# A change to a kernel

A Trainium2 kernel in Tile. Each change is traced through the code before it is run; then its result is given, and at the end why.

## The inputs

The reference program's inputs, by name, type and shape:

~~~text
x: float32 [1, 2048, 256]
ctx_1024: float32 [1, 1601, 256]
mask_Bx1xSxS2_bf0: bool [1, 1, 2048, 1601]
g_xattn: float32 [2]
g_ffn: float32 [2]
L0_xattn_wq_w: float32 [256, 256]
L0_xattn_wq_b: float32 [256]
L0_xattn_wk_w: float32 [256, 256]
L0_xattn_wk_b: float32 [256]
L0_xattn_wv_w: float32 [256, 256]
L0_xattn_wv_b: float32 [256]
L0_xattn_wo_w: float32 [256, 256]
L0_xattn_wo_b: float32 [256]
L0_xattn_ln_g: float32 [256]
L0_xattn_ln_b: float32 [256]
L0_ffn_w_gate: int32 [768, 256]
L0_ffn_w_up: int32 [768, 256]
L0_ffn_w_down: int32 [256, 768]
L1_xattn_Wq: float32 [256, 256]
L1_xattn_bq: float32 [256]
L1_xattn_Wk: float32 [256, 256]
L1_xattn_bk: float32 [256]
L1_xattn_Wv: float32 [256, 256]
L1_xattn_bv: float32 [256]
L1_xattn_Wo: float32 [256, 256]
L1_xattn_bo: float32 [256]
L1_ffn_gate_w: float32 [64, 256]
L1_ffn_gate_bias: float32 [64]
L1_ffn_Wg: float32 [64, 176, 256]
L1_ffn_Wu: float32 [64, 176, 256]
L1_ffn_Wd: float32 [64, 256, 176]
L1_ffn_Sg: float32 [352, 256]
L1_ffn_Su: float32 [352, 256]
L1_ffn_Sd: float32 [256, 352]
~~~

## The kernel

This version passes the check below. Parts that the changes do not touch are left out, as marked.

~~~python
from contextlib import ExitStack
import concourse.bass as bass
import concourse.tile as tile
from concourse import mybir
from concourse._compat import with_exitstack
F32 = mybir.dt.float32
I32 = mybir.dt.int32
U32 = mybir.dt.uint32
U8 = mybir.dt.uint8
AF = mybir.ActivationFunctionType
ALU = mybir.AluOpType
AX = mybir.AxisListType
PSUM = bass.MemoryType.PSUM
DRAM = bass.MemoryType.DRAM
P = 128
T = 2048
NK = 1601
D = 256
H = 16
HD = 16
TB = 512
NTB = T // TB
NQ = 4
KT = [(i * P, min(P, NK - i * P)) for i in range((NK + P - 1) // P)]
# ... lines 25 to 28 left out
E = 64
NG = 8
TOPG = 4
I = 176
SI = 2 * I
# ... lines 34 to 45 left out
def bc(ap, axis, n):
    x = ap.unsqueeze(axis)
    shape = list(x.shape)
    shape[axis] = n
    return x.to_broadcast(shape)
@with_exitstack
def flamingo_kernel(ctx: ExitStack, tc: tile.TileContext, a: dict, out: bass.AP):
    nc = tc.nc
    cp = ctx.enter_context(tc.tile_pool(name="cp", bufs=1, side="left"))
    small = ctx.enter_context(tc.tile_pool(name="small", bufs=4, side="left"))
    dram = ctx.enter_context(tc.tile_pool(name="dram", bufs=1, space=DRAM))
# ... lines 57 to 59 left out
    xres = cp.tile([P, T // P, D], F32, name="xres")
# ... lines 61 to 63 left out
    swg = cp.tile([P, 2, SI], F32, name="swg")
    swu = cp.tile([P, 2, SI], F32, name="swu")
# ... lines 66 to 78 left out
    nc.scalar.activation(th, rows[:, R_G : R_G + 4], AF.Tanh)
    def row(start, n=D):
        return rows[:, start : start + n]
    def blk(tb):
        return slice(4 * tb, 4 * tb + 4)
    def toks(tb):
        return slice(tb * TB, (tb + 1) * TB)
    def layernorm_pieces(src, dst, table=False):
        st = small.tile([P, 4, 6], F32, tag="st", name="st")
        mv = small.tile([P, 4, 2], F32, tag="mv", name="mv")
        rstd = small.tile([P, 4], F32, tag="rstd", name="rstd")
        shift = None if table else small.tile([P, 4], F32, tag="shift", name="shift")
        def spread(i0):
            for i in range(i0, i0 + 2):
                nc.vector.bn_stats(st[:, i, :], src[:, i, :])
                nc.vector.bn_aggr(mv[:, i, :], st[:, i, :])
        def apply():
            v = small.tile([P, 4], F32, tag="v", name="v")
            y = small.tile([P, 4], F32, tag="y", name="y")
            t = small.tile([P, 4], F32, tag="t", name="t")
            nc.vector.tensor_scalar(v, mv[:, :, 1], EPS, EPS, ALU.add, ALU.max)
            if table:
                nc.scalar.activation(t, v, AF.Sqrt)
                nc.vector.reciprocal(y, t)
                steps = 1
            else:
                nc.vector.tensor_scalar(t.bitcast(I32), v.bitcast(I32), 1, None, ALU.logical_shift_right)
                nc.vector.tensor_scalar(y.bitcast(I32), t.bitcast(I32), -1.0, float(0x5F3759DF), ALU.mult, ALU.add)
                steps = 3
            nc.vector.tensor_scalar(v, v, -0.5, None, ALU.mult)
            for i in range(steps):
                nc.vector.tensor_mul(t, y, y)
                nc.vector.tensor_mul(t, t, v)
                nc.vector.scalar_tensor_tensor(rstd if i == steps - 1 else y, t, 1.5, y, ALU.add, ALU.mult)
            if table:
                for i in range(4):
                    nc.vector.tensor_scalar(
                        dst[:, i, :], src[:, i, :], mv[:, i, 0:1], rstd[:, i : i + 1], ALU.subtract, ALU.mult
                    )
            else:
                nc.vector.scalar_tensor_tensor(shift, mv[:, :, 0], -1.0, rstd, ALU.mult, ALU.mult)
        def write(i0):
            for i in range(i0, i0 + 2):
# ... lines 122 to 131 stand in the diff
        for i in range(4):
            nc.tensor.transpose(ps[:, i * P : (i + 1) * P], src[:, i, k * P : (k + 1) * P], ident)
        if k == 0 and not both:
            nc.vector.tensor_copy(dst[:, k, :], ps)
        else:
            nc.scalar.copy(dst[:, k, :], ps)
    def transpose_block(src, dst, psum):
        for k in range(2):
            transpose_half(src, dst, psum, k)
    xtab = dram.tile([T + P, D], F32, name="xtab")
    lists = dram.tile([(E + 1) * T, 2], F32, name="lists")
    sums = [dram.tile([T + P, D], F32, name=f"sums{j}") for j in range(2)]
# ... lines 144 to 155 left out
    def init_lists(init):
# ... lines 157 to 161 left out
        )
        nc.gpsimd.memset(nothing, 0.0)
        nc.scalar.dma_start(
            lists.rearrange("(e n s) c -> e n (s c)", n=T // P, s=P),
            bc(empty.rearrange("e p c -> e (p c)"), 1, T // P),
        )
# ... lines 168 to 177 stand in the diff
            sc = st["sc"] = tile_([E], "sc")
            nc.vector.tensor_scalar_add(sc, away, 1.0)
            nc.vector.reciprocal(sc, sc)
            choice = st["choice"] = tile_([E], "choice")
            nc.vector.scalar_tensor_tensor(choice, sc, -1e30, bc(row(R_GB, E), 1, g), ALU.max, ALU.add)
            st["top"] = tile_([NG, 8], "top")
            st["masked"] = tile_([E], "masked")
            nc.vector.memset(st["masked"], 0.0)
        def best(i):
            for f in range(NG):
                nc.vector.max(st["top"][:, i, f, :], st["choice"][:, i, f * 8 : (f + 1) * 8])
        def groups():
            top = st["top"]
            gs = tile_([NG], "gs")
            nc.vector.tensor_add(gs, top[:, :, :, 0], top[:, :, :, 1])
            ahead = st["ahead"] = tile_([NG, NG], "ahead")
            tie = tile_([NG, NG], "tie")
            other, own = bc(gs, 2, NG), bc(gs, 3, NG)
            nc.vector.tensor_tensor(ahead, other, own, ALU.is_gt)
            nc.vector.tensor_tensor(tie, other, own, ALU.is_equal)
            nc.vector.tensor_mul(tie, tie, bc(tri, 1, g))
            nc.vector.tensor_add(ahead, ahead, tie)
        def mask():
            rank = tile_([NG], "rank")
            nc.vector.reduce_sum(rank, st["ahead"], axis=AX.X)
            nc.vector.tensor_scalar(rank, rank, float(TOPG), None, ALU.is_lt)
            emask = tile_([E], "emask")
            nc.vector.tensor_copy(emask.rearrange("p i (g e) -> p i g e", e=8), bc(rank, 3, 8))
            nc.vector.copy_predicated(st["masked"], emask.bitcast(U32), st["choice"])
        def eight():
            masked = st["masked"]
            rest = tile_([E], "rest")
            top8 = tile_([8], "top8")
            for i in range(g):
                nc.vector.max(top8[:, i, :], masked[:, i, :])
                nc.vector.match_replace(rest[:, i, :], top8[:, i, :], masked[:, i, :], SENTINEL)
            sel = taken[:, slice(n0, n0 + g), :]
            nc.vector.tensor_tensor(sel, rest, masked, ALU.not_equal)
            w = st["w"] = tile_([E], "w")
            nc.vector.tensor_mul(w, sel, st["sc"])
        def before():
            flat = taken[:, slice(n0, n0 + g), :].rearrange("p i e -> p (i e)")
            ps = psum()
            nc.tensor.matmul(ps[:, : g * E], earlier, flat, start=True, stop=True)
            nc.tensor.matmul(ps[:, g * E : 2 * g * E], ones, flat, start=True, stop=True)
            place = st["place"] = tile_([E], "place")
# ... lines 224 to 226 left out
        def places():
            place = st["place"]
            nc.vector.tensor_mul(place, place, taken[:, slice(n0, n0 + g), :])
            at = st["at"] = tile_([8], "at")
            for i in range(g):
                nc.vector.max(at[:, i, :], place[:, i, :])
            slot = st["slot"] = tile_([8], "slot", I32)
            nc.vector.tensor_scalar(slot, at, -1.0, None, ALU.add)
            pair = st["pair"] = tile_([8, 2], "pair")
            nc.gpsimd.iota(
                pair[:, :, :, 0],
                [[P, g], [0, 8]],
                base=n0 * P,
# ... lines 240 to 242 left out
        def same():
            eq = st["same"] = tile_([8, E], "same")
            nc.vector.tensor_tensor(eq, bc(st["place"], 2, 8), bc(st["at"], 3, E), ALU.is_equal)
        def own():
            nc.vector.tensor_mul(st["same"], st["same"], bc(st["w"], 2, 8))
        def sort():
            w8 = st["w8"] = tile_([8], "w8")
            nc.vector.reduce_sum(w8, st["same"], axis=AX.X)
        def weights():
            tot = tile_([], "tot")
            nc.vector.reduce_sum(tot, st["w8"], axis=AX.X)
            nc.vector.tensor_scalar_add(tot, tot, 1e-20)
# ... lines 255 to 263 stand in the diff
                    in_=st["pair"][:, i, k, :],
                    in_offset=None,
# ... lines 266 to 285 stand in the diff
        wq1 = att.tile([P, 2, NQ * P], F32, name="wq1")
        wo1 = att.tile([P, NQ, D], F32, name="wo1")
        maxpad = [att.tile([P, 4, P], F32, name=f"maxpad{i}") for i in range(2)]
        nc.gpsimd.memset(Va, 1.0)
        for m in maxpad:
            nc.gpsimd.memset(m, 0.0)
        with tc.tile_pool(name="wA", bufs=1, side="left") as wA, tc.tile_pool(
            name="psA", bufs=6, space=PSUM
        ) as psA:
# ... lines 295 to 300 left out
            def psum():
                return psA.tile([P, TB], F32, tag="ps", name="ps")
            with tc.tile_pool(name="kv", bufs=1, side="left") as kv, tc.tile_pool(
                name="psKV", bufs=1, space=PSUM
            ) as psKV:
                cT = kv.tile([P, 2, NK], F32, name="cT")
                wkv0 = kv.tile([P, 2, 2 * D], F32, name="wkv0")
                wk1 = kv.tile([P, 2, NQ * P], F32, name="wk1")
# ... lines 309 to 315 left out
                for tb in range(NTB):
                    nc.sync.dma_start(
                        xres[:, blk(tb), :], a["x"][toks(tb), :].rearrange("(n p) d -> p n d", p=P)
# ... lines 319 to 324 left out
                nc.sync.dma_start(swg, a["Sg"].rearrange("(k p) i -> p k i", p=P))
                nc.sync.dma_start(swu, a["Su"].rearrange("(k p) i -> p k i", p=P))
                for c, (i0, n) in enumerate(SCH):
                    nc.sync.dma_start(swd[:n, c, :], a["Sd"][i0 : i0 + n, :])
                for tb in range(NTB):
                    mk = kv.tile([P, 4, 1604], U8, tag="mk", name="mk", bufs=1)
                    nc.gpsimd.memset(mk[:, :, NK:1604], 0)
                    nc.gpsimd.dma_start(
                        mk[:, :, :NK], a["mask"][toks(tb), :].rearrange("(n p) s -> p n s", p=P)
# ... lines 334 to 336 left out
                    nc.vector.tensor_scalar(anym, anym, 0.0, SENTINEL, ALU.not_equal, ALU.mult)
                    nc.vector.tensor_scalar(pen[:, blk(tb)], anym, 1e10, None, ALU.mult)
                ktv = [psKV.tile([P, P], F32, name=f"ktv{h}") for h in range(2)]
                def ktv_step(t):
                    ks = KT[t][1]
                    for h in range(2):
                        nc.tensor.matmul(
                            ktv[h],
                            kv0[:ks, t, h * P : (h + 1) * P],
                            kv0[:ks, t, D + h * P : D + (h + 1) * P],
# ... lines 347 to 349 left out
                for t, (k0, ks) in enumerate(KT):
                    ps = psum()
                    for k in range(2):
                        nc.tensor.matmul(
                            ps[:ks, :], cT[:, k, k0 : k0 + ks], wkv0[:, k, :], start=(k == 0), stop=(k == 1)
                        )
                    nc.vector.tensor_add(kv0[:ks, t, :], ps[:ks, :], rows[:ks, R_BKV : R_BKV + 2 * D])
                    ps = psum()
                    for k in range(2):
                        nc.tensor.matmul(
                            ps[:ks, :D], cT[:, k, k0 : k0 + ks], wv1[:, k, :], start=(k == 0), stop=(k == 1)
                        )
                    nc.vector.tensor_add(
                        Va[:ks, t, :, :HD],
# ... lines 364 to 389 left out
            with tc.tile_pool(name="bA", bufs=2, side="left") as bA:
# ... lines 391 to 393 left out
                def project(tb):
                    qT = bA.tile([P, 2, TB], F32, tag="qT", name="qT")
                    cxT = bA.tile([P, 2, TB], F32, tag="cxT", name="cxT")
                    for h in range(2):
                        ps = psum()
                        for k in range(2):
                            nc.tensor.matmul(
                                ps,
                                wq0[:, k, h * P : (h + 1) * P],
                                xnT0[tb][:, k, :],
                                start=(k == 0),
                                stop=(k == 1),
                            )
                        nc.scalar.activation(qT[:, h, :], ps, AF.Identity, bias=bq0[:, h : h + 1])
                    for h in range(2):
                        ps = psum()
                        nc.tensor.matmul(ps, kvm[:, h, :], qT[:, h, :], start=True, stop=True)
                        nc.scalar.copy(cxT[:, h, :], ps)
                    return cxT
                def attend(tb, cxT):
                    y = bA.tile([P, 4, D], F32, tag="yA", name="yA")
                    z = bA.tile([P, 4, D], F32, tag="zA", name="zA", bufs=1)
                    for i in range(4):
# ... lines 417 to 426 left out
                        nc.vector.scalar_tensor_tensor(
                            y[:, i, :], ps[:, :D], pen[:, n : n + 1], row(R_BO0), ALU.add, ALU.add
# ... lines 429 to 431 left out
                    nc.vector.tensor_mul(z, z, bc(row(R_LNG), 1, 4))
                    nc.vector.tensor_add(z, z, bc(row(R_LNB), 1, 4))
                    nc.vector.scalar_tensor_tensor(
                        xres[:, blk(tb), :], z, th[:, 0:1], xres[:, blk(tb), :], ALU.mult, ALU.add
                    )
                def norm2(tb):
                    xn = bA.tile([P, 4, D], F32, tag="yA", name="xn2")
                    layernorm(xres[:, blk(tb), :], xn)
                    xnT = bA.tile([P, 2, TB], F32, tag="xnT", name="xnT2", bufs=3)
                    transpose_block(xn, xnT, psum)
                    return xnT
                def gate_up(xnT):
                    hT = []
                    for c in range(NHC):
                        pg, pu = psum(), psum()
                        for w, ps in ((wg, pg), (wu, pu)):
                            for k in range(2):
                                nc.tensor.matmul(
                                    ps, w[:, k, c * P : (c + 1) * P], xnT[:, k, :], start=(k == 0), stop=(k == 1)
                                )
                        s = bA.tile([P, TB], F32, tag="sA", name="sA")
                        nc.scalar.activation(s, pg, AF.Silu)
                        h = bA.tile([P, TB], F32, tag="hA", name="hA", bufs=NHC + 2)
                        nc.vector.tensor_mul(h, s, pu)
                        hT.append(h)
                    return hT
                def down(tb, hT):
                    for i in range(4):
                        ps = psum()
# ... lines 461 to 469 left out
                        nc.vector.scalar_tensor_tensor(
                            xres[:, n, :], ps[:, :D], th[:, 1:2], xres[:, n, :], ALU.mult, ALU.add
                        )
                for tb in range(NTB):
                    xn0[tb] = bA.tile([P, 4, D], F32, tag="xn0", name="xn0", bufs=3)
                    layernorm(xres[:, blk(tb), :], xn0[tb])
                    xnT0[tb] = bA.tile([P, 2, TB], F32, tag="xnT", name="xnT0", bufs=3)
                    transpose_block(xn0[tb], xnT0[tb], psum)
                    if tb > 0:
                        attend(tb - 1, project(tb - 1))
                attend(NTB - 1, project(NTB - 1))
                xnT2 = norm2(0)
                for tb in range(NTB):
                    nxt = norm2(tb + 1) if tb + 1 < NTB else None
                    down(tb, gate_up(xnT2))
                    xnT2 = nxt
        cp2 = ctx.enter_context(tc.tile_pool(name="cp2", bufs=1, side="left"))
        xnT4 = cp2.tile([P, 2, T], F32, name="xnT4")
        with tc.tile_pool(name="bB", bufs=2, side="left") as bB, tc.tile_pool(
            name="psS", bufs=3, space=PSUM
        ) as psS, tc.tile_pool(name="psM", bufs=2, space=PSUM) as psM, tc.tile_pool(
            name="psV", bufs=1, space=PSUM
        ) as psV, tc.manual_schedule(engines={nc.tensor.engine, nc.vector.engine, nc.scalar.engine, nc.sync.engine}):
            def psm():
                return psS.tile([P, TB], F32, tag="pss", name="psm")
            def pair():
                return psM.tile([P, 2, TB], F32, tag="psm2", name="psm2")
            def queries(tb, qT):
                xn = bB.tile([P, 4, D], F32, tag="xnB", name="xnB")
                xnT = bB.tile([P, 2, TB], F32, tag="xnTB", name="xnTB", bufs=1)
                def project(q):
                    ps = psm()
                    for k in range(2):
                        nc.tensor.matmul(
                            ps, wq1[:, k, q * P : (q + 1) * P], xnT[:, k, :], start=(k == 0), stop=(k == 1)
                        )
# ... lines 506 to 514 stand in the diff
                    self.q, self.qT = u % NQ, qT
                    self.pad = maxpad[u % 2]
                    self.part = bB.tile([P, 4, 4, 4], F32, tag="part", name="part")
                    self.groups = [(i, c) for i in range(4) for c in range(3)] + [None]
                def mm(self, out, i, j, k0, ks):
                    r = slice(32 * j, 32 * j + 32)
                    nc.tensor.matmul(
                        out,
                        self.qT[r, self.q, i * P : (i + 1) * P],
                        KTa[r, self.q, k0 : k0 + ks],
# ... lines 525 to 527 left out
                def half(self, j0):
                    group = self.groups[0]
                    if j0 == 2:
                        self.groups.pop(0)
                    ps = pair()
                    n = NK - 3 * TB
                    heads = slice(j0, j0 + 2)
                    def job(j):
                        if group is not None:
                            i, c = group
                            self.mm(ps[:, j - j0, :], i, j, c * TB, TB)
                        else:
                            for i in range(4):
                                self.mm(ps[:, j - j0, i * n : (i + 1) * n], i, j, 3 * TB, n)
                    def reduce():
                        if group is not None:
# ... lines 544 to 551 left out
                    return job, reduce
                def alone(self):
                    for j0 in (0, 2):
                        job, reduce = self.half(j0)
                        job(j0)
                        job(j0 + 1)
                        reduce()
                def finish(self):
                    qm = bB.tile([P, TB], F32, tag="qm", name="qm")
                    def reduce():
                        nc.vector.reduce_max(
                            self.pad.rearrange("p i (j r) -> p i j r", r=32)[:, :, :, HD], self.part, axis=AX.X
                        )
                    def turn():
                        ps = psm()
# ... lines 567 to 573 stand in the diff
                    ps = psm()
                    for i in range(4):
                        nc.tensor.matmul(
                            ps[:, 4 * i : 4 * i + 4], av[:, i * P : (i + 1) * P], sel[:, 0:P:32], start=True, stop=True
                        )
                    nc.vector.reciprocal(rec, ps[:, :16].rearrange("p (i j) -> p i j", j=4))
                wide = bB.tile([P, 4, 4, 32], F32, tag="wide", name="wide", bufs=1)
                def widen():
                    nc.scalar.copy(wide, bc(rec, 3, 32))
                def scale():
                    ps = psm()
                    for i in range(4):
                        nc.tensor.transpose(
# ... lines 587 to 593 stand in the diff
                    ps = psm()
                    for q in range(NQ):
                        nc.tensor.matmul(
                            ps[:, :D],
                            atT[:, q, i * P : (i + 1) * P],
                            wo1[:, q, :],
                            start=(q == 0),
                            stop=(q == NQ - 1),
                        )
                    nc.vector.tensor_add(t[:, i, :], ps[:, :D], row(R_BO1))
                    if i == 3:
# ... lines 605 to 611 stand in the diff
                aways[tb] = bB.tile([P, 4, E], F32, tag="away", name="away", bufs=1)
                def gate():
                    ps = psm()
                    for i in range(4):
                        n = 4 * tb + i
                        for k in range(2):
                            nc.tensor.matmul(
                                ps[:, i * E : (i + 1) * E],
                                xnT4[:, k, n * P : (n + 1) * P],
                                wgate[:, k, :],
                                start=(k == 0),
                                stop=(k == 1),
                            )
                    nc.scalar.activation(
# ... lines 626 to 652 stand in the diff
                    ps = pair()[:, 0, :]
# ... lines 654 to 660 stand in the diff
                        )
                    def add():
                        nc.vector.scalar_tensor_tensor(
                            o[0][:, i, :], ps[:, :D], th[:, 3:4], xres[:, 4 * tb + i, :], ALU.mult, ALU.add
                        )
                        if i == 3:
                            nc.sync.dma_start(sums[0][toks(tb), :].rearrange("(n p) d -> p n d", p=P), o[0])
                    return add
                return [
                    *[lambda c=c, i0=i0, n=n: up(c, i0, n) for c, (i0, n) in enumerate(SCH)],
                    lambda: None,
                    *[lambda i=i: down(i) for i in range(4)],
                ]
            def tile_table():
                st = {}
                def numbers():
                    cnt = bB.tile([P, E], F32, name="cnt", bufs=1)
                    nc.vector.tensor_sub(cnt, carry, ebase)
                    ps = psm()
                    nc.tensor.matmul(ps[:E, :P], cnt, ones, start=True, stop=True)
                    nt = st["nt"] = bB.tile([E, P], F32, name="nt", bufs=1)
                    nc.vector.tensor_scalar(nt, ps[:E, :P], 0.0, None, ALU.is_gt)
                    for j in range(1, T // S):
                        nc.vector.scalar_tensor_tensor(nt, ps[:E, :P], float(j * S * P), nt, ALU.is_gt, ALU.add)
                def experts():
                    notafter = bB.tile([E, E], F32, name="notafter", bufs=1)
                    nc.vector.tensor_add(notafter, earlier[:E, :E], ident[:E, :E])
                    ps = psm()
                    nc.tensor.matmul(ps[:, :E], st["nt"], notafter, start=True, stop=True)
                    upto = bB.tile([P, E], F32, name="upto", bufs=1)
                    nc.vector.tensor_copy(upto, ps[:, :E])
                    nc.vector.tensor_copy(count, upto[0:1, E - 1 : E])
                    done = bB.tile([P, E], F32, name="done", bufs=1)
                    nc.vector.tensor_scalar(done, upto, pidx, None, ALU.is_le)
                    te = st["te"] = bB.tile([P, 1], F32, name="te", bufs=1)
                    nc.vector.reduce_sum(te, done, axis=AX.X)
                    nc.vector.tensor_mul(done, done, upto)
                    first = bB.tile([P, 1], F32, name="first", bufs=1)
                    nc.vector.reduce_max(first, done, axis=AX.X)
                    at = bB.tile([P, 1], F32, name="at1", bufs=1)
                    nc.vector.tensor_sub(at, pidx, first)
                    nc.vector.scalar_tensor_tensor(at, te, float(T // S), at, ALU.mult, ALU.add)
                    ati = lists_at["ati"] = bB.tile([P, 1], I32, name="ati", bufs=1)
                    nc.vector.tensor_scalar(ati, at, float(E * T // S), None, ALU.min)
                    nc.vector.tensor_scalar(te, te, float(E - 1), None, ALU.min)
                def turn():
# ... lines 707 to 713 stand in the diff
                nc.gpsimd.indirect_dma_start(
                    out=got,
                    out_offset=None,
                    in_=lists.rearrange("(t s) c -> t (s c)", s=S),
                    in_offset=bass.IndirectOffsetOnAxis(ap=lists_at["ati"].bitcast(U32), axis=0),
                )
                gotv = got.rearrange("t (j p c) -> t j p c", p=P, c=2)
                def turn(j, c, dst):
                    ps = psm()
                    nc.tensor.transpose(ps[:, :P], gotv[:, j, :, c], ident)
                    nc.vector.tensor_copy(dst[:, j, :], ps[:, :P])
                return [
                    lambda j=j, c=c, dst=dst: turn(j, c, dst) for c, dst in ((0, ids), (1, rws)) for j in range(NJ)
                ]
            NU = NTB * NQ
            LEAD = 2
            qTs = {}
            def block_queries(tb):
# ... lines 732 to 753 stand in the diff
                ps = psm()
                nc.tensor.matmul(ps[:ks], KTa[r, u % NQ, k0 : k0 + ks], qms[u][r, :], start=True, stop=True)
                es[j] = bB.tile([P, TB], F32, tag="es", name="es", bufs=9)
                nc.scalar.activation(es[j][:ks], ps[:ks], AF.Exp, scale=0.25)
            pvs = {}
            def weighted(u, t, es, half):
                ks = KT[t][1]
                if t == 0 and half == 0:
                    pvs[u] = psV.tile([P, TB], F32, tag="pv", name="pv")
                cs = slice(half * TB // 2, (half + 1) * TB // 2)
                for j in range(4):
                    nc.tensor.matmul(
                        pvs[u][32 * j : 32 * j + 32, cs],
                        Va[:ks, t, 4 * (u % NQ) + j, :],
                        es[j][:ks, cs],
                        start=(t == 0 and half == 0),
                        stop=(t == NKT - 1 and half == 1),
                    )
                if t == NKT - 1 and half == 1:
                    tb, q = divmod(u, NQ)
                    if q == 0:
# ... lines 775 to 798 stand in the diff
                        if ahead is not None:
                            job, reduce = ahead.half(2 * half)
                        score(u, t, sa, es)
                        if job is not None:
                            job(2 * half + 1)
                            job(2 * half)
                            reduce()
                        score(u, t, sb, es)
# ... lines 807 to 834 stand in the diff
    bE = ctx.enter_context(tc.tile_pool(name="bE", bufs=3, side="left"))
    psX = ctx.enter_context(tc.tile_pool(name="psX", bufs=2, space=PSUM))
    psAB = ctx.enter_context(tc.tile_pool(name="psAB", bufs=2, space=PSUM))
    psC = ctx.enter_context(tc.tile_pool(name="psC", bufs=2, space=PSUM))
    psY = ctx.enter_context(tc.tile_pool(name="psY", bufs=2, space=PSUM))
    tiles = {}
# ... lines 841 to 845 left out
    def load(t):
        e = nc.sync.value_load(tes[0:1, t : t + 1], min_val=0, max_val=E - 1)
        wgu = fixed("wgu", t, 6, lambda n: wE.tile([P, 2, 2 * I], F32, name=n, bufs=1))
        for name, c0, i0, n in (("Wg", 0, 0, I), ("Wu", I, IA, I - IA), ("Wu", 2 * I - IA, 0, IA)):
            nc.sync.dma_start(
                wgu[:, :, c0 : c0 + n],
                a[name].rearrange("(k p) i -> p k i", p=P)[:, :, bass.ds(e * I + i0, n)],
# ... lines 853 to 867 left out
    def turn(t, xg):
        ps = fixed("pxt", t, 2, lambda n: psX.tile([P, 2, S], F32, tag="px", name=n))
# ... lines 870 to 875 left out
    def up(t, xT, wgu):
        pab = fixed("pab", t, 2, lambda n: psAB.tile([P, 2, S], F32, tag="pab", name=n))
        pc = fixed("pc", t, 2, lambda n: psC.tile([P, S], F32, tag="pc", name=n))
        for dst, c0, n in ((pab[:IA, 0, :], 0, IA), (pc, IA, P), (pab[:IA, 1, :], 2 * I - IA, IA)):
            for k in range(2):
                nc.tensor.matmul(dst, wgu[:, k, c0 : c0 + n], xT[:, k, :], start=(k == 0), stop=(k == 1))
# ... lines 882 to 884 left out
        nc.scalar.activation(s[:IA, 0, :], pab[:IA, 0, :], AF.Silu)
        nc.scalar.activation(s[:IC, 1, :], pc[:IC], AF.Silu)
# ... lines 887 to 889 left out
    def down(t, h, wd):
        py = fixed("py", t, 2, lambda n: psY.tile([P, NJ, D], F32, tag="py", name=n))
        for j in range(NJ):
            for c, n in enumerate((IA, I - IA)):
# ... lines 894 to 897 left out
        for j in range(NJ):
            nc.vector.tensor_scalar(y[:, j, :], py[:, j, :], rws[:, j, t : t + 1], None, ALU.mult)
            nc.gpsimd.indirect_dma_start(
                out=sums[j],
# ... lines 902 to 904 left out
                compute_op=ALU.add,
            )
    n = nc.values_load(count, min_val=0, max_val=NT)
    with tc.manual_schedule(), ExitStack() as ifs:
        ws, xgs, xTs, hs = {}, {}, {}, {}
# ... lines 910 to 921 left out
    for tb in range(NTB):
# ... lines 923 to 1019 left out
~~~

## The check

Each version is built for the chip and then run in the instruction-level simulator with its race detector on. The run must end, and the outputs must be finite and agree with the reference within bounds. A version can fail by a data race, a semaphore race, a deadlock, NaN or inf, wrong values, a read of memory that it has not written, or a refusal by the build. The simulator fills memory that was never written with NaN and refuses most reads of bytes that still belong to an earlier tile. Tile gives a tile its slot at its first write; tiles of one tag take their slots in the order in which the code first writes them, while other ready work may be reordered; a deadlock over slots is found when the kernel is built.

## Change 1, to the kernel above

~~~diff
--- before.py
+++ after.py
@@ -122,10 +122,10 @@
                 nc.scalar.activation(
                     dst[:, i, :], src[:, i, :], AF.Identity, bias=shift[:, i : i + 1], scale=rstd[:, i : i + 1]
                 )
-        pieces = [lambda: spread(0), lambda: spread(2), apply]
-        return pieces if table else [*pieces, lambda: write(0), lambda: write(2)]
+        pieces = [(1, lambda: spread(0)), (1, lambda: spread(2)), (1, apply)]
+        return pieces if table else [*pieces, (2, lambda: write(0)), (1, lambda: write(2))]
     def layernorm(src, dst):
-        for piece in layernorm_pieces(src, dst, True):
+        for _, piece in layernorm_pieces(src, dst, True):
             piece()
     def transpose_half(src, dst, psum, k, both=False):
         ps = psum()
@@ -168,10 +168,10 @@
         nc.scalar.dma_start(xtab[T:, :], nothing)
         nc.scalar.dma_start(sums[0][T:, :], nothing)
         nc.scalar.dma_start(sums[1].rearrange("(n p) d -> p n d", p=P), bc(nothing, 1, T // P + 1))
-    def route(n0, g, away, pool, psum):
+    def route(n0, g, away, pool, psum, paced):
         def tile_(shape, name, dtype=F32):
             return pool.tile(
-                [P, g, *shape], dtype, tag=name, name=name, bufs=2 if name in ("slot", "pair") else 1
+                [P, g, *shape], dtype, tag=name, name=name, bufs=2 if name in ("slot", "pair", "w8", "rec8") else 1
             )
         st = {}
         def choose():
@@ -255,9 +255,15 @@
             rec = tile_([], "rec8")
             nc.vector.reciprocal(rec, tot)
             nc.vector.tensor_scalar(rec, rec, 2.5, th[:, 3:4], ALU.mult, ALU.mult)
-            nc.vector.tensor_mul(st["pair"][:, :, :, 1], st["w8"], bc(rec, 2, 8))
-        def put(i):
-            for k in range(8):
+            st["rec"] = rec
+            if not paced:
+                nc.vector.tensor_mul(st["pair"][:, :, :, 1], st["w8"], bc(rec, 2, 8))
+        def put(i, ks):
+            for k in ks:
+                if paced:
+                    nc.scalar.activation(
+                        st["pair"][:, i, k, 1:2], st["w8"][:, i, k : k + 1], AF.Copy, scale=st["rec"][:, i : i + 1]
+                    )
                 ins = nc.gpsimd.indirect_dma_start(
                     out=lists,
                     out_offset=bass.IndirectOffsetOnAxis(ap=st["slot"][:, i, k : k + 1].bitcast(U32), axis=0),
@@ -266,20 +272,22 @@
                 )
                 tc.declare_no_dep(ins.ins, group="put", reason="slots are distinct")
                 tc.add_to_no_dep_group("put", ins.ins)
-        return [
-            choose,
-            *[lambda i=i: best(i) for i in range(g)],
-            groups,
-            mask,
-            eight,
-            before,
-            places,
-            same,
-            own,
-            sort,
-            weights,
-            *[lambda i=i: put(i) for i in range(g)],
+        main = [
+            (2, choose),
+            *[(1, lambda i=i: best(i)) for i in range(g)],
+            (1, groups),
+            (1, mask),
+            (1, eight),
+            (2, before),
+            (1, places),
+            (1, same),
+            (2, own),
+            (2, sort),
+            (2, weights),
         ]
+        if paced:
+            return main, [(2, lambda i=i, k=k: put(i, [k])) for i in range(g) for k in range(8)]
+        return main + [(1, lambda i=i: put(i, range(8))) for i in range(g)], []
     with tc.tile_pool(name="att", bufs=1, side="right") as att:
         KTa = att.tile([P, NQ, NK], F32, name="KTa")
         Va = att.tile([P, NKT, H, 32], F32, name="Va")
@@ -506,9 +514,9 @@
                     nc.scalar.activation(qT[:, q, :], ps, AF.Identity, bias=bqp[:, q : q + 1])
                 return [
                     *layernorm_pieces(xres[:, blk(tb), :], xn),
-                    lambda: transpose_half(xn, xnT, psm, 0, True),
-                    lambda: transpose_half(xn, xnT, psm, 1, True),
-                    *[lambda q=q: project(q) for q in range(NQ)],
+                    (2, lambda: transpose_half(xn, xnT, psm, 0, True)),
+                    (2, lambda: transpose_half(xn, xnT, psm, 1, True)),
+                    *[(3 if q == 0 else 2, lambda q=q: project(q)) for q in range(NQ)],
                 ]
             class Max:
                 def __init__(self, u, qT):
@@ -567,7 +575,7 @@
                         for i in range(4):
                             nc.tensor.transpose(ps[:, i * P : (i + 1) * P], self.pad[:, i, :], ident)
                         nc.vector.tensor_add(qm, self.qT[:, self.q, :], ps)
-                    return qm, [reduce, turn]
+                    return qm, [(1, reduce), (2, turn)]
             def normalise(q, av, atT):
                 rec = bB.tile([P, 4, 4], F32, tag="rec", name="rec")
                 def sums():
@@ -587,7 +595,7 @@
                             ps[:, i * P : (i + 1) * P], wide[:, i].rearrange("p j r -> p (j r)"), ident
                         )
                     nc.vector.tensor_mul(atT[:, q, :], av, ps)
-                return [sums, widen, scale]
+                return [(2, sums), (2, widen), (2, scale)]
             def finish_block(tb, atT):
                 t = bB.tile([P, 4, D], F32, tag="xnB", name="tB")
                 def project(i):
@@ -605,7 +613,7 @@
                         nc.vector.scalar_tensor_tensor(
                             xres[:, blk(tb), :], t, th[:, 2:3], xres[:, blk(tb), :], ALU.mult, ALU.add
                         )
-                return [lambda i=i: project(i) for i in range(4)]
+                return [(3 if i == 0 else 2, lambda i=i: project(i)) for i in range(4)]
             aways = {}
             def norm4(tb):
                 xn = bB.tile([P, 4, D], F32, tag="xnB", name="xn4")
@@ -626,27 +634,30 @@
                         aways[tb], ps[:, : 4 * E].rearrange("p (i e) -> p i e", e=E), AF.Exp, scale=-1.0
                     )
                     nc.sync.dma_start(xtab[toks(tb), :].rearrange("(n p) d -> p n d", p=P), xn)
+                (_, first), *rest = layernorm_pieces(xres[:, blk(tb), :], xn)
                 return [
-                    *layernorm_pieces(xres[:, blk(tb), :], xn),
-                    lambda: transpose_half(xn, xnT4[:, :, toks(tb)], psm, 0, True),
-                    lambda: transpose_half(xn, xnT4[:, :, toks(tb)], psm, 1, True),
-                    gate,
+                    (2, first),
+                    *rest,
+                    (2, lambda: transpose_half(xn, xnT4[:, :, toks(tb)], psm, 0, True)),
+                    (2, lambda: transpose_half(xn, xnT4[:, :, toks(tb)], psm, 1, True)),
+                    (3, gate),
                 ]
-            def shared(tb):
-                hs = []
+            def shared(tb, hs):
                 o = []
                 def up(c, i0, n):
-                    pg, pu = psm(), psm()
-                    for w, ps in ((swg, pg), (swu, pu)):
+                    ps = pair()
+                    for j, w in enumerate((swg, swu)):
                         for k in range(2):
                             nc.tensor.matmul(
-                                ps[:n], w[:, k, i0 : i0 + n], xnT4[:, k, toks(tb)], start=(k == 0), stop=(k == 1)
+                                ps[:n, j, :], w[:, k, i0 : i0 + n], xnT4[:, k, toks(tb)], start=(k == 0), stop=(k == 1)
                             )
-                    sg = bB.tile([P, TB], F32, tag="es", name="sS", bufs=9)
-                    h = bB.tile([P, TB], F32, tag="es", name="hS", bufs=9)
-                    nc.scalar.activation(sg[:n], pg[:n], AF.Silu)
-                    hs.append(h)
-                    return lambda: nc.vector.tensor_mul(h[:n], sg[:n], pu[:n])
+                    t = hs[:n, 3, :]
+                    nc.scalar.activation(t, ps[:n, 0, :], AF.Tanh, scale=0.5)
+                    def product():
+                        h = hs[:n, c, :]
+                        nc.vector.scalar_tensor_tensor(h, t, 1.0, ps[:n, 0, :], ALU.add, ALU.mult)
+                        nc.vector.scalar_tensor_tensor(h, h, 0.5, ps[:n, 1, :], ALU.mult, ALU.mult)
+                    return product
                 def down(i):
                     if i == 0:
                         o.append(bB.tile([P, 4, D], F32, tag="xnB", name="oS"))
@@ -654,7 +665,7 @@
                     for c, (i0, n) in enumerate(SCH):
                         nc.tensor.matmul(
                             ps[:, :D],
-                            hs[c][:n, i * P : (i + 1) * P],
+                            hs[:n, c, i * P : (i + 1) * P],
                             swd[:n, c, :],
                             start=(c == 0),
                             stop=(c == len(SCH) - 1),
@@ -707,7 +718,7 @@
                     ps = psm()
                     nc.tensor.transpose(ps[:1, :P], st["te"], ident)
                     nc.vector.tensor_copy(tes, ps[:1, :P])
-                return [numbers, experts, turn]
+                return [(1, numbers), (1, experts), (1, turn)]
             lists_at = {}
             def read_lists():
                 got = bB.tile([P, S * 2], F32, name="got", bufs=1)
@@ -732,22 +743,38 @@
                 qTs[tb] = bB.tile([P, NQ, TB], F32, tag="qTB", name="qTB")
                 return queries(tb, qTs[tb])
             qms = {}
-            for piece in block_queries(0):
+            for _, piece in block_queries(0):
                 piece()
             first = Max(0, qTs[0])
             while first.groups:
                 first.alone()
             qms[0], last = first.finish()
-            for piece in last:
+            for _, piece in last:
                 piece()
             ahead = Max(1, qTs[0])
             for _ in range(LEAD):
                 ahead.alone()
             atTs = {}
-            pieces = []
+            class Chain:
+                def __init__(self):
+                    self.pieces, self.since = [], -99
+                def add(self, pieces):
+                    if not self.pieces:
+                        self.since = slot
+                    self.pieces += pieces
+                def pop(self):
+                    if not self.pieces or slot < self.since + self.pieces[0][0]:
+                        return False
+                    self.since = slot
+                    self.pieces.pop(0)[1]()
+                    return True
+            slot = 0
+            maxima, asking, giving, puts = chains = [Chain() for _ in range(4)]
             def small_stage():
-                if pieces:
-                    pieces.pop(0)()
+                nonlocal slot
+                slot += 1
+                any(chain.pop() for chain in chains[:3])
+                puts.pop()
             def score(u, t, j, es):
                 k0, ks = KT[t]
                 r = slice(32 * j, 32 * j + 32)
@@ -775,24 +802,38 @@
                         atTs[tb] = bB.tile([P, NQ, TB], F32, tag="atT", name="atT", bufs=1)
                     av = bB.tile([P, TB], F32, tag="av", name="av")
                     nc.scalar.copy(av, pvs.pop(u))
-                    pieces.extend(normalise(q, av, atTs[tb]))
+                    giving.add(normalise(q, av, atTs[tb]))
                     if q == NQ - 1:
-                        pieces.extend(finish_block(tb, atTs[tb]) + norm4(tb))
+                        giving.add(finish_block(tb, atTs[tb]) + norm4(tb))
                         for i in range(0, 4, 2):
-                            pieces.extend(route(4 * tb + i, 2, aways[tb][:, i : i + 2, :], bB, psm))
+                            main, later = route(
+                                4 * tb + i, 2, aways[tb][:, i : i + 2, :], bB, psm, tb + 1 < NTB
+                            )
+                            giving.add(main + ([(1, lambda x=later: puts.add(x))] if later else []))
+            late = None
+            def step():
+                nonlocal late
+                rest = steps.pop(0)() if steps else None
+                if late is not None:
+                    late()
+                late = rest
+            steps = []
             before = None
             for u in range(NU):
                 tb, q = divmod(u, NQ)
                 for t in range(NKT):
-                    if t == 1 and q == NQ - 2 and tb + 1 < NTB:
-                        pieces += block_queries(tb + 1)
+                    if t == 6 and q == 1 and tb + 1 < NTB:
+                        asking.add(block_queries(tb + 1))
                     if ahead is not None and not ahead.groups:
                         qms[u + 1], last = ahead.finish()
-                        pieces = last + pieces
+                        maxima.add(last)
                         ahead = None
                         if u + 2 < NU:
-                            assert len(pieces) == 2 or (u + 2) % NQ
+                            assert not asking.pieces or (u + 2) % NQ
                             ahead = Max(u + 2, qTs[(u + 2) // NQ])
+                    if u == NU - 1 and t == 0:
+                        hs = bB.tile([P, NQ, TB], F32, tag="qTB", name="hS")
+                        steps += [step for b in range(NTB - 1) for step in shared(b, hs)]
                     es = {}
                     for half, (sa, sb) in enumerate(((3, 2), (0, 1))):
                         job = None
@@ -807,28 +848,22 @@
                         if before is not None:
                             weighted(*before, half)
                         small_stage()
+                        step()
                     before = (u, t, es)
+                assert not maxima.pieces
             for half in range(2):
                 weighted(*before, half)
-            steps = [step for tb in range(NTB) for step in shared(tb)]
-            pieces += tile_table()
-            late = None
-            def step():
-                nonlocal late
-                rest = steps.pop(0)()
-                if late is not None:
-                    late()
-                late = rest
-            between = {7: 1, 8: 1, 15: 2, 21: 1, 23: 1, 29: 2, 35: 1, 37: 1, 43: 1, 44: 1}
-            assert len(pieces) == 46
-            for n, piece in enumerate(pieces):
+            assert not asking.pieces
+            steps += shared(NTB - 1, hs)
+            between = {7: 1, 8: 1, 15: 1, 23: 1, 29: 1, 37: 1, 43: 1, 44: 1}
+            pieces = puts.pieces + giving.pieces + tile_table()
+            print(len(puts.pieces), len(giving.pieces), len(steps))
+            for n, (_, piece) in enumerate(pieces):
                 piece()
                 for _ in range(between.get(n, 0)):
                     step()
-            while steps:
+            while steps or late is not None:
                 step()
-            if late is not None:
-                late()
             for piece in read_lists():
                 piece()
     wE = ctx.enter_context(tc.tile_pool(name="wE", bufs=6, side="right"))
~~~

### Trace

**Step 1. Hunks in order.**
- Layernorm pieces become `(delay, function)` pairs; `layernorm` unpacks them.
- `route` gains `paced`; tags `w8` and `rec8` get two slots. The weight product moves into `put`, as a ScalarE `AF.Copy` with a per-partition scale. `route` now returns a main list and a later list.
- `queries`, `finish`, `normalise`, `finish_block`, `norm4` and `tile_table` carry delays.
- `shared` now uses `pair()` banks (`psM`, two slots), and `hs` rows 0 to 2 with row 3 as the tanh scratch, in place of `es` tiles.
- The single `pieces` list becomes four `Chain`s driven by `slot`.
- Shared steps of blocks 0 to 2 move into unit 15. `hs` takes tag `qTB`.
- The tail loop is rebuilt from what the chains still hold.

**Step 2. Names and unpacking.** Do all callers unpack the pairs? `for _, piece in block_queries(0)`, `for _, piece in last`, `pop(0)[1]()` and `for n, (_, piece) in enumerate(pieces)` do, and `read_lists` still returns bare functions. `nonlocal slot` and `nonlocal late` both bind in `flamingo_kernel`, since `slot` inside `places` is a separate local. Closed.

**Step 3. Operands of `put`.** The input is `w8[:, i, k:k+1]`, the scale `rec[:, i:i+1]`, both [P,1] in SBUF, and the output is one column of `pair`. The Trainium skill allows a [128,1] pointer scale for an ACTIVATE. `w8` is written in `sort` and `rec` in `weights`, both ahead of `puts.add`. Closed.

**Step 4. The maxima chain.** `Max(1)` has 13 groups less `LEAD` 2, so 11; they run out at t = 10 and `finish` comes at t = 11. At that point `slot` is 26u + 22. `reduce` pops at 26u + 23 and `turn` at 26u + 25. The unit's last slot is 26u + 26, so `assert not maxima.pieces` holds. The next `Max` also has 11 groups left after t = 11 and 12, so the pattern repeats each unit.

**Step 5. `hs` in tag `qTB`.** The pool has two slots, and `hs` is the fifth tile after `qTs[0..3]`, so it needs the slot of `qTs[2]`. `Max(8)` to `Max(11)` read that block, in units 6 to 10; unit 15 comes later. Closed.

**Step 6. How long does an `av` live?** The lines are `av = bB.tile([P, TB], F32, tag="av", name="av")` and `nc.scalar.copy(av, pvs.pop(u))`, issued at once at a unit's end. Its readers, `sums` and `scale`, sit in the `giving` chain, which is first in, first out. `bB` has `bufs=2`, so two `av` tiles can be live. Can a third be written before the oldest is read?

Take the end of block 0. `weighted(3, 12, es, 1)` runs in unit 4 at t = 0, half 1, with `slot` = 105. Call that relative slot 0. The next `av` copies, for units 4, 5 and 6, come at relative 26, 52 and 78.

**Step 7. Slots taken by other chains.** `any(chain.pop() for chain in chains[:3])` runs at most one piece per slot, with maxima first, then asking, then giving. Maxima pops fall at relative 22, 24, 48, 50, 74 and 76. Asking is filled in unit 5 (q = 1) at t = 6, relative 37. With delays 1,1,1,2,1,2,2,3,2,2,2 it pops at 38, 39, 40, 42, 43, 45, 47, 51 (50 belongs to maxima), 53, 55 and 57.

**Step 8. The giving chain by hand.**
- `normalise(3)`: 2, 4, 6.
- `finish_block`: 9, 11, 13, 15.
- `norm4`: 17, 18, 19, 21, then 23 since 22 is taken; the transposes 25 and 27; `gate` 30.
- First `route`: `choose` 32, `best` 33 and 34, `groups` 35, `mask` 36, `eight` 37; `before` would be 39 and slips to 41; `places` 44; `same` 46; `own` 49; `sort` 52; `weights` 54; the `puts.add` piece 56.
- Second `route`: 58, 59, 60, 61, 62, 63, 65, 66, 67, 69, 71, 73; `puts.add` slips from 74 to 75.
- `normalise` of unit 4: `sums` 77, `widen` 79, `scale` 81.

**Step 9. The collision.** At relative 78, ahead of the small stage that makes 79, unit 6's `nc.scalar.copy(av, ...)` is written. The live `av` tiles are those of units 4 and 5. Unit 4's last reader is `nc.vector.tensor_mul(atT[:, q, :], av, ps)` in `scale`, written at 81; unit 5's readers come later still. No slot is free.

Could the copy simply be held until `scale` runs? `scale` transposes `wide`, which `widen` fills by `nc.scalar.copy(wide, bc(rec, 3, 32))`, written at 79 on ScalarE after the blocked copy. `manual_schedule(engines={... nc.scalar.engine ...})` names ScalarE, so its written order stands, and the Trainium skill describes that queue as strict FIFO. The copy needs the slot, the slot needs `scale`, `scale` needs `widen`, and `widen` stands behind the copy. That is a cycle.

**Step 10. Is the margin real?** With no collisions the delays sum to 6 + 9 + 14 + 18 + 18 + 6 = 71, which would fit below 78. The ten lost slots (one at 22, two at 39 to 40, two at 42 to 43, then 45, 48, 51, 55 and 74) carry it to 81. In unit 12 nothing is asked, so `scale` of that unit comes at 73 and fits. The overrun therefore first shows in block 1, where `tb + 1 < NTB` lets `asking` in.

**Step 11. Shared steps.** `up(c)` issues `nc.scalar.activation(t, ps[:n, 0, :], AF.Tanh, scale=0.5)` with `t = hs[:n, 3, :]`, one scratch row for every c. `step` runs `rest = steps.pop(0)()` before `late()`. Is chunk 0's tanh still there when `product` for chunk 0 is issued? `up(1)` has already been issued and overwritten row 3. Product 0 therefore reads chunk 1's tanh, and product 1 reads chunk 2's in partitions 0 to 95. Only product 2, followed by `lambda: None`, is right. Dependencies follow written order, so nothing restores the value, and the shared expert's output would be wrong.

**Step 12. PSUM of the shared steps.** Two `pair` slots: `up(2)` comes after product 0 is issued, so each third pair finds its slot's reader already written. In unit 15 `ahead` is None, so no maxima pair competes. This holds.

**Step 13. Tail.** `steps` holds 24 entries in unit 15 against 26 calls, so `late` drains. Leftover `puts` go first in `pieces`, shifting the `between` positions, but `while steps or late is not None` finishes the rest.

**Step 14. Weighing.** Two faults stand. The `av` slot cycle is met while the kernel is built, before any value exists. The overwritten tanh row would give finite wrong values if the build got through. The slot count has a margin of three, and the order of ScalarE is fixed, so a deadlock is forecast first, with wrong values as the second possibility.

Verdict before the run: it deadlocks (chance of passing: 3 in 100).

### Result

The version deadlocked.

~~~text
DeadlockException: Deadlock detected!
Tile pair_6610 (needed by I-6611, InstIota from kernel.py::236) is waiting for a slot of tag 'pair' (without tag= or offset=, a tile's tag is its name) of pool 'bB' (bufs=2); all of that tag's slots are held by pair_4365, pair_4861.
Tile av_5137 (needed by I-5138, InstTensorCopy from kernel.py::804) is waiting for a slot of tag 'av' (without tag= or offset=, a tile's tag is its name) of pool 'bB' (bufs=2); all of that tag's slots are held by av_3974, av_4553.
Tile pv_5154 (needed by I-5155, InstMatmult from kernel.py::792) is waiting for a slot of tag 'pv' (without tag= or offset=, a tile's tag is its name) of pool 'psV' (bufs=1); all of that tag's slots are held by pv_4573.
If the tiles on a line above must be live at the same time, raise bufs= for their tag or give some of them another tag.
  line 1051, in kernel: with _tile.TileContext(nc) as tc:
~~~

## Trying a fix

Steps 8 and 9 found it: av_5137 is unit 6's copy, av_3974 and av_4553 those of units 4 and 5; `pair` and `pv` wait behind. Step 11's tanh overwrite is mended too, as is tail `between`: entries 7 and 8 precede block 3's transposes, contradicting step 13.

~~~diff
--- before.py
+++ after.py
@@ -282,7 +282,7 @@
             (1, places),
             (1, same),
-            (2, own),
-            (2, sort),
-            (2, weights),
+            (1, own),
+            (1, sort),
+            (1, weights),
         ]
         if paced:
@@ -652,5 +652,5 @@
                                 ps[:n, j, :], w[:, k, i0 : i0 + n], xnT4[:, k, toks(tb)], start=(k == 0), stop=(k == 1)
                             )
-                    t = hs[:n, 3, :]
+                    t = hs[:n, c, :]
                     nc.scalar.activation(t, ps[:n, 0, :], AF.Tanh, scale=0.5)
                     def product():
@@ -856,10 +856,10 @@
             assert not asking.pieces
             steps += shared(NTB - 1, hs)
-            between = {7: 1, 8: 1, 15: 1, 23: 1, 29: 1, 37: 1, 43: 1, 44: 1}
+            between = {15: 1, 23: 1, 29: 1, 37: 1, 43: 1, 44: 1}
             pieces = puts.pieces + giving.pieces + tile_table()
             print(len(puts.pieces), len(giving.pieces), len(steps))
             for n, (_, piece) in enumerate(pieces):
                 piece()
-                for _ in range(between.get(n, 0)):
+                for _ in range(between.get(n - len(pieces) + 46, 0)):
                     step()
             while steps or late is not None:
~~~

With the three delays at 1, the second `route` hands over at 71 and unit 4's pieces come at 73, 75 and 77, before the copy at 78; no memory is added. Each tanh stays in its chunk's row until its product. Counting `between` from the end puts every tail step after `gate`. The margin is one slot, and left-out lines or another hidden fault remain the risk, so a pass is likely, not certain. Chance of passing: 77 in 100.

The patched version passed the check.

The run bears out the patch as a whole: the build ends and the outputs agree; it was not run on a chip. It cures the slot cycle and gives up one slot of spacing each before `own`, `sort` and `weights`, and the early places of the tail's first two shared steps, which now run later. By the same count a third slot for `av` would also break the cycle, if memory allows; that was not run. The `t` and `between` hunks were not run alone, so they rest on the code.

## Why change 1 failed

The deciding rule comes from the message and the code: `av` has two slots, and on an engine under `tc.manual_schedule` a write that waits for a slot also holds back every later instruction of that engine, here `widen`, without which `scale` cannot free the slot. Before the change `pieces` popped one per slot without delays: block 0 had 43 pieces, so unit 4's `normalise` ran well before the third copy.

On a chip. The build stops while the instructions are being ordered, so no program exists and nothing reaches a chip.

The trace in hindsight. The forecast was right. Step 9 decided it, and a recount of Steps 4, 7, 8 and 10 gives the same slots, the sum of 71, the ten lost slots, and 73 for unit 12.

By the printed code Step 13 missed a fault, so Step 14's "Two faults stand" is one short. In the tail `steps` holds only `shared(NTB - 1, hs)`, and the transposes in `norm4` come no earlier than pieces 12 and 13, with leftover `puts` moving them later still. So `up(0)` and `up(1)` would read block 3's part of `xnT4` before it is written.

Steps 11 and 13 take three chunks from `SCH`, whose lines are left out; `SI` of 352 against `P` of 128 makes that likely. Step 11's shared tanh row was not run, as the build stopped first. The patched version has neither of these two faults, but its pass does not test them singly. Steps 12 and 13 stay untested for the failing version.

To carry over. When pieces that read a rotating tile are moved into a delayed first-in, first-out queue, add up the delays and the slots lost to higher-priority queues, and compare the last reader's position with the write that needs the tile's slot again on a manually ordered engine. A reader written after that write makes a deadlock when it, or something it needs, stands behind the write in that engine's order.
